# A change to a kernel

A Trainium2 kernel in raw Bass. Each change is traced through the code before it is run; then its result is given, and at the end why.

## The inputs

From the reference program:

~~~python
kernel_name = 'mk_xattn_ffn_d1_seqx_r8_f9c058'
~~~

The reference program's inputs, by name, type and shape:

~~~text
x: float32 [16, 56, 128]
ctx_1024: float32 [16, 1500, 128]
mask_BxSxS2_bf1: bool [16, 56, 1500]
L0_xattn_Wq: float32 [16, 128, 64]
L0_xattn_Wk: float32 [16, 128, 64]
L0_xattn_Wv: float32 [16, 128, 64]
L0_xattn_Wo: float32 [1024, 128]
L0_ffn_ln1_w: float32 [128]
L0_ffn_ln2_w: float32 [128]
L0_ffn_wq: float32 [128, 128]
L0_ffn_wk: float32 [128, 64]
L0_ffn_wv: float32 [128, 64]
L0_ffn_wo: float32 [128, 128]
L0_ffn_router_w: float32 [128, 8]
L0_ffn_w_gate: float32 [8, 128, 448]
L0_ffn_w_up: float32 [8, 128, 448]
L0_ffn_w_down: float32 [8, 448, 128]
~~~

## The kernel

This version passes the check below. Parts that the changes do not touch are left out, as marked.

~~~python
from contextlib import ExitStack
import concourse.bass as bass
from concourse import mybir
ALU = mybir.AluOpType
ACT = mybir.ActivationFunctionType
AX_X = mybir.AxisListType.X
F32 = mybir.dt.float32
F32R = mybir.dt.float32r
BF16 = mybir.dt.bfloat16
I32 = mybir.dt.int32
U8 = mybir.dt.uint8
B, SQ, D = 16, 56, 128
SK = 1500
H, DH = 16, 64
KT = 125
NT = SK // KT
HALF = H // 2 * SQ
# ... lines 18 to 21 left out
HA, DA, E, M = 16, 8, 8, 448
DUOS, WIDE = E // 2, 2 * M
MT = 128
NM = WIDE // MT
HSTEPS = DUOS * NM
STEPS = 2 * HSTEPS
HPAIRS = B // 4
MIDDLE, MH = M // MT, M % MT
LOW = 32
NA, LAG_E = 5, 4
RMS_EPS = 1e-6
SCALE_A = float(1.0 / DA ** 0.5)
PAIRS = B // 2
ROW2 = 64
ROWS = ROW2 + SQ
CH = 500
NCH = SK // CH
# ... lines 39 to 41 left out
RSQRT_SEED, NEWTON_STEPS = 0x5F3759DF, 3
HEADS_FOLD = 4
TILES, TR = 7, 128
MAIN, REST = 2 * SQ, 8
TILES_OF = (4, 3)
CHUNKS = TILES * NCH
# ... lines 48 to 58 stand in the diff
    free = NO_SCORES[1 if b == B - 2 else b % 2]
    return None if u in free else u - sum(v < u for v in free)
def completed(b, u):
    b, u = (b, u - 1) if u else (b - 1, UNITS - 1)
    d = chunk_at(b, u)
    if d is None or not 1 <= b + 1 < B:
        return None
    i, c = chunk(b + 1, d)
    return (b + 1, i) if c == NCH - 1 else None
EXP_NEXT, INVERT_NEXT, NORMALISE_NEXT = (11, 13, 16, 19), (13, 15, 18, 21), (14, 16, 19, 22)
EXP_OWN, INVERT_OWN, NORMALISE_OWN = (1, 4, 6), (3, 6, 8), (4, 7, 9)
EXP_LAST, INVERT_LAST = (0, 2, 4), (1, 3, 5)
SLOTS = 11
NP = 3
LAG = 2
V_TILES = 3
V_PIECES, VP = NT // V_TILES, V_TILES * D
# ... lines 76 to 82 stand in the diff
STATS_AT, NORM_AT, TURN_ROWS_AT, QK_AT, ROPE_AT, ROT_AT = 8, (10, 11, 13), 15, 18, 19, 20
VALUES_AT, KEYS_AT, ATTEND_AT, TAKE_ATT_AT, TURN_ATT_AT, WEIGH_AT = 2, 3, 8, (10, 12), (13, 15), 17
TAKE_AO_AT, OUT_AT = 18, 21
SETUP_AT = 8
ROOTS_0, SCALE_0, TURN_0, LOGITS_0, EXP_0, RANK_0, PICK_0, TURN_GATES_0 = (0, 1, 2, 4), 6, 8, 11, 13, (14, 15), 16, 19
# ... lines 88 to 96 left out
HH = HA // 2
GROUP = 32
def xattn_ffn_kernel(nc: bass.Bass, t, out):
    ctx, cross, folding = ExitStack(), ExitStack(), ExitStack()
    with ctx:
# ... lines 102 to 109 left out
        x_rows = kept("x_rows", [128, PAIRS, D])
        ident = kept("ident", [128, 128])
        stats = kept("stats", [128, PAIRS, 6])
        moments = kept("moments", [128, PAIRS, 2])
        nrm = kept("nrm", [128, 4, PAIRS])
# ... lines 115 to 120 left out
        z = kept("z", [128, PAIRS, D])
        pair_v, pair_y, pair_a = (kept(f"pair_{n}", [128, PAIRS, 2]) for n in "vya")
# ... lines 123 to 137 left out
        xnT = sb("xnT", [128, PAIRS, D])
# ... lines 139 to 156 left out
        w_vo = early("w_vo", [2 * DH, 2, 2, HEADS_FOLD, D])
        folding.close()
        o_pair = sb("o_pair", [D, H, 128])
        w_q = early("w_q", [2 * DH, 2, HEADS_FOLD, D])
        w_k = early("w_k", [2 * DH, 2, HEADS_FOLD, D])
        xn = early("xn", [128, PAIRS, D])
# ... lines 163 to 208 left out
        pT = [bank(f"pT{i}") for i in range(2)]
        misc = [bank(f"misc{i}") for i in range(2)]
        banks = scores + outT
        routes = ((scores[1], scores[0]), misc)
        s_x = sem("s_x")
        s_wqk, s_wvo, s_const = sem("s_wqk"), sem("s_wvo"), sem("s_const")
        s_set = sem("s_set")
# ... lines 216 to 220 left out
        s_fold = sem("s_fold")
        s_wqk2 = sem("s_wqk2")
        s_folded = sem("s_folded")
        s_xn = sem("s_xn")
        s_xT, s_xT_used = sem("s_xT"), sem("s_xT_used")
        s_raw_kT, s_raw_v = sem("s_raw_kT"), sem("s_raw_v")
        s_raw_mask = [sem(f"s_raw_mask{i}") for i in range(RAW_MASKS)]
        s_kT_hi, s_kT_lo, s_v_hi, s_v_lo = sem("s_kT_hi"), sem("s_kT_lo"), sem("s_v_hi"), sem("s_v_lo")
        s_bias = sem("s_bias")
        s_q, s_q_hi, s_q_lo = sem("s_q"), sem("s_q_hi"), sem("s_q_lo")
# ... lines 231 to 264 left out
        def query_parts(tile, pair, k, two):
            g, folded = FOLD_ORDER[k], misc[k % 2][:, 0:HEADS_FOLD * ROWS].rearrange("p (h n) -> p h n", n=ROWS)
            rows = folded[:, :, ROW2 * two:ROW2 * two + SQ]
            whole = HEADS_FOLD if g < 3 else 2
            parts = [(tile[:, 2 * g:2 * g + whole // 2, 0:MAIN].rearrange("p t (h n) -> p t h n", h=2),
                      rows[:, 0:whole, :].rearrange("p (t h) n -> p t h n", h=2))]
            if g == 3:
                parts.append((tile[:, :, MAIN:TR].rearrange("p t (h n) -> p h t n", h=2),
                              rows[:, 2:4, :].rearrange("p h (t n) -> p h t n", n=REST)))
            return parts
        def own_columns(tile):
# ... lines 276 to 287 stand in the diff
                if b:
                    sp.wait_ge(s_kT_lo, NCH * b)
                sp.dma_start(raw_kT[:], t["ctxT"][b]).then_inc(s_raw_kT, 16)
            def load_values(b):
                if b:
                    sp.wait_ge(s_v_lo, V_PIECES * b)
                sp.dma_start(raw_v[:], t["ctx"][b]).then_inc(s_raw_v, 16)
            def load_mask(n):
                if n >= RAW_MASKS:
                    sp.wait_ge(s_bias, n - RAW_MASKS + 1)
                sp.dma_start(raw_mask[n % RAW_MASKS][:], t["mask"][n]).then_inc(s_raw_mask[n % RAW_MASKS], 16)
# ... lines 299 to 304 left out
            for k, name in enumerate(("wvT", "wo")):
                sp.dma_start(w_vo[:, k], t[name]).then_inc(s_wvo, 16)
            load_keys(1)
            for n in range(RAW_MASKS + 2, TILES + RAW_MASKS + 1):
                load_mask(n)
            for n, w in attn_w.items():
                sp.dma_start(w[:], t[f"attn_{n}"]).then_inc(s_small, 16)
            for c, name in ((router, "router"), (ln_w, "ln_w"), (cos_t, "cos"), (sin_t, "sin"),
                            (head_sel, "head_sel"), (v_sel, "v_sel")):
                sp.dma_start(c[:], t[name]).then_inc(s_small, 16)
            sp.dma_start(att[:, 0:HH, :], t["causal"]).then_inc(s_small, 16)
            for b in range(B - 1):
                for k in range(TILES):
# ... lines 318 to 321 left out
                    if TILES * (b + 1) + RAW_MASKS + 1 + k < TILES * B:
                        load_mask(TILES * (b + 1) + RAW_MASKS + 1 + k)
            def load_up(e):
                sp.dma_start(up_raw[e][:], t["w_up"][e]).then_inc(s_up_raw[e], 16)
            def load_down(e):
                sp.dma_start(down_raw[e][:], t["w_down"][e]).then_inc(s_down_raw[e], 16)
            sp.wait_ge(s_masked, CHUNKS * B)
            load_up(0)
            sp.dma_start(rank_tri[:], t["rank_tri"]).then_inc(s_mixed, 16)
            sp.dma_start(expert_sel_f[:], t["expert_sel"]).then_inc(s_mixed, 16)
            sp.wait_ge(s_v_lo, V_PIECES * B)
            sp.wait_ge(s_pT, UNITS * (B - 1))
# ... lines 334 to 336 left out
            sp.wait_ge(s_y, PAIRS)
# ... lines 338 to 340 left out
            for c in range(2):
                sp.wait_ge(s_final, c + 1)
                for half in range(2):
                    sp.dma_start(out.rearrange("(t two) q d -> two q t d", two=2)[half][:, 4 * c:4 * c + 4],
                                 z[ROW2 * half:ROW2 * half + SQ, 4 * c:4 * c + 4, :]).then_inc(s_out, 16)
# ... lines 346 to 366 stand in the diff
                    pe.wait_ge(s_q_lo, 4 * pair + k - 1)
                elif pair >= 2 and k == 0:
                    pe.wait_ge(s_rope, 2 * (pair - 1))
                elif pair >= 2:
                    pe.wait_ge(s_twice, pair - 1)
                for i in range(HEADS_FOLD):
                    mm = nc.tensor.matmul(misc[k % 2][:, i * ROWS:(i + 1) * ROWS], a_w[:, HEADS_FOLD * g + i, :],
                                          xnT[:, pair, 0:ROWS], start=True, stop=True)
                mm.then_inc(s_q, 1)
            def score(b, d):
                (i, c), n = chunk(b, d), CHUNKS * b + d
                q, ks = b % 2, slice(c * CH, c * CH + CH)
                if i == 0:
                    pe.wait_ge(s_kT_lo, NCH * b + c + 1)
                if c == 0 and i % 2 == 0:
                    pe.wait_ge(s_q_lo, 4 * (b // 2) + min(i // 2 + 2, 4))
# ... lines 383 to 388 left out
            def turn(b, u):
                half, j, n = u // NT, u % NT, UNITS * b + u
                if j == 0:
                    pe.wait_ge(s_p, TILES * b + (TILES_OF[0], TILES)[half])
                if n >= 2:
                    pe.wait_ge(s_p_lo, n - 1)
                for i in range(TILES_OF[half]):
                    slot = (TILES * b + TILES_OF[0] * half + i) % SLOTS
                    mm = nc.tensor.transpose(pT[n % 2][0:KT, i * TR:(i + 1) * TR], p_rows[slot][:, j * KT:(j + 1) * KT],
                                             ident[:])
                mm.then_inc(s_pT, 1)
            def weigh(n):
                b, u = n // UNITS, n % UNITS
                half, j, w = u // NT, u % NT, n % NP
                vs, cols = slice(j * D, (j + 1) * D), TILES_OF[half] * TR
                o = outT[half][:, 0:cols]
                if u < NT and j % V_TILES == 0:
                    pe.wait_ge(s_v_lo, V_PIECES * b + j // V_TILES + 1)
# ... lines 407 to 412 left out
            def project(pair, k):
                if k == 0:
                    pe.wait_ge(s_o, 4 * (pair + 1))
                    pe.wait_ge(s_q_lo, 4 * min(pair + 2, PAIRS))
                    if pair:
                        pe.wait_ge(s_z, pair)
                for h in range(HEADS_OUT * k, HEADS_OUT * (k + 1)):
                    mm = nc.tensor.matmul(misc[0][0:ROWS, 0:D], o_pair[:, h, 0:ROWS], b_w[:, h, :],
                                          start=(h == 0), stop=(h == H - 1))
                if k == len(PROJECT_AT) - 1:
                    mm.then_inc(s_y, 1)
            def step(b):
                last = b == B - 1
# ... lines 426 to 448 left out
            def turn_rows(i):
# ... lines 450 to 452 left out
                nc.tensor.transpose(misc[1][:, 0:ROWS], zn[0:ROWS, :], ident[0:ROWS, 0:ROWS]).then_inc(s_hT, 1)
            def query_key(i):
# ... lines 455 to 458 left out
                for k, name in enumerate(("k", "q", "k_turned", "q_turned")):
                    mm = nc.tensor.matmul(misc[0][:, ROWS * k:ROWS * (k + 1)], attn_w[name][:], hT_pair[:],
                                          start=True, stop=True)
                mm.then_inc(s_qk, 1)
            def values(i):
                pe.wait_ge(s_twice, i + 1)
                pe.wait_ge(s_q_lo, 4 * min(i + 3, PAIRS))
                for two in range(2):
                    mm = nc.tensor.matmul(misc[1][0:2 * SQ, D * two:D * (two + 1)], hT_twice[:, two, :], attn_w["v"][:],
                                          start=True, stop=True)
                mm.then_inc(s_v, 1)
            def attend(i):
# ... lines 471 to 476 left out
                for two in range(2):
                    for c in range(2):
                        rows = slice(DH * c, DH * (c + 1))
                        mm = nc.tensor.matmul(misc[c][ROW2 * two:ROW2 * two + SQ, 0:HALF], batch(rot[rows, 1], two),
                                              k_heads[rows, two, :, :], start=False, stop=True)
                        if two == 1:
                            mm.then_inc(s_att, 1)
            def turn_attention(i, c):
                pe.wait_ge(s_att_exp, 2 * i + c + 1)
                for k in range(HH // 2):
                    hp = HH // 2 * c + k
                    mm = nc.tensor.transpose(misc[c][0:2 * SQ, ROWS * k:ROWS * (k + 1)], att[0:ROWS, 2 * hp:2 * hp + 2, :],
                                             ident[0:ROWS, 0:ROWS])
                mm.then_inc(s_attT, 1)
            def weigh_values(i):
# ... lines 492 to 501 left out
                for r in range(2):
                    for j in range(HH // 2):
                        mm = nc.tensor.matmul(misc[0][GROUP * j:GROUP * (j + 1), 128:128 + ROWS],
                                              v_ones[:, GROUP * r:GROUP * (r + 1)], attT[:, 2 * j + r, :],
                                              start=(r == 0), stop=(r == 1))
                        if r == 1:
                            mm.then_inc(s_ao, 1)
            def project_output(i):
                pe.wait_ge(s_aoT_sb, i + 1)
                nc.tensor.matmul(misc[0][0:ROWS, 0:D], aoT[:], attn_w["o"][:], start=True, stop=True).then_inc(s_wo, 1)
# ... lines 512 to 529 left out
            def turn_normal(c):
                if c == 0:
                    pe.wait_ge(s_masked, CHUNKS * B)
                for i in range(HPAIRS):
                    pe.wait_ge(s_zn2, HPAIRS * c + i + 1)
                    mm = nc.tensor.transpose(routes[c][1][:, 128 * i:128 * (i + 1)], z2[:, i, :], ident[:])
                mm.then_inc(s_h2, 1)
            def route(c):
                pe.wait_ge(s_h2_sb, c + 1)
                for i in range(HPAIRS):
                    mm = nc.tensor.matmul(routes[c][0][0:ROWS, E * i:E * i + E], hT[:, 128 * i:128 * i + ROWS],
                                          router[:], start=True, stop=True)
                mm.then_inc(s_logits, 1)
            def turn_gates(c):
                pe.wait_ge(s_gates, c + 1)
                for i in range(HPAIRS):
                    mm = nc.tensor.transpose((scores[1], misc[1])[c][0:E, 128 * i:128 * i + ROWS],
                                             gates[0:ROWS, HPAIRS * c + i, :], ident[0:ROWS, 0:ROWS])
                mm.then_inc(s_gT, 1)
# ... lines 549 to 580 left out
            def down(n):
# ... lines 582 to 592 left out
                for which, rows in parts:
                    w = E * half + 2 * e + which
                    first, last = m == (0, MIDDLE)[which], m == (MIDDLE, NM - 1)[which]
                    if first and w >= 2:
                        pe.wait_ge(s_gated, w - 1)
                    o = pT[which][:, 0:HALF]
                    nc.tensor.matmul(o, down_hi[e][rows, m, :], act_hi[n % NA][rows, :], start=first, stop=False)
                    nc.tensor.matmul(o, down_hi[e][rows, m, :], act_lo[n % NA][rows, :], start=False, stop=False)
                    mm = nc.tensor.matmul(o, down_lo[e][rows, m, :], act_hi[n % NA][rows, :], start=False, stop=last)
                mm.then_inc(s_down, 1)
            def turn_back(c):
                pe.wait_ge(*((s_moeT, 1), (s_sum, 2 * (E - 2)))[c])
                pe.wait_ge(s_gc_sb, 2 * E)
                for k in range(HPAIRS):
                    mm = nc.tensor.transpose(misc[c][0:ROWS, D * k:D * (k + 1)],
                                             moeT[:, 128 * (HPAIRS * c + k):128 * (HPAIRS * c + k) + ROWS], ident[:])
                mm.then_inc(s_moe, 1)
            def turn_last():
                pe.wait_ge(s_moeT, 2)
                pe.wait_ge(s_final, 1)
                for k in range(HPAIRS):
                    mm = nc.tensor.transpose(misc[0][0:ROWS, D * k:D * (k + 1)], hT[:, 128 * k:128 * k + ROWS], ident[:])
                mm.then_inc(s_moe, 1)
            def last_pair(n):
                i = PAIRS - 1
# ... lines 618 to 628 left out
                if n in TURN_ATT_L:
                    turn_attention(i, TURN_ATT_L.index(n))
                if n == WEIGH_L:
                    weigh_values(i)
                if n == OUT_L:
                    project_output(i)
                if n == TURN_1:
                    turn_normal(1)
                if n == LOGITS_1:
# ... lines 638 to 661 stand in the diff
                weigh(n)
            for n in range(STEPS + LAG_E):
                if n < STEPS:
                    inner(n)
                if n < E // 2:
# ... lines 667 to 679 left out
        def _(act):
            def take_weights(which, g):
                act.wait_ge(s_fold, len(banks) + g + 1 if which else FOLD_ORDER.index(g) + 1)
                rows = slice(HEADS_FOLD * g, HEADS_FOLD * (g + 1))
                if which:
                    nc.scalar.copy(b_w[:, rows, :], misc[g % 2][:]).then_inc(s_folded, 1)
                else:
                    nc.scalar.activation(a_w[:, rows, :], banks[g][:], ACT.Copy, scale=-SCALE).then_inc(s_folded, 1)
            def split_keys(b, c):
                if c == 0:
                    act.wait_ge(s_raw_kT, 16 * (b + 1))
                if b:
                    act.wait_ge(s_scores, CHUNKS * (b - 1) + last_use(b - 1, c) + 1)
                ks = slice(c * CH, (c + 1) * CH)
                nc.scalar.copy(kT_hi[:, ks], raw_kT[:, ks]).then_inc(s_kT_hi, 1)
            def split_values(b, c):
                if c == 0:
                    act.wait_ge(s_raw_v, 16 * (b + 1))
                if b:
                    act.wait_ge(s_pv, UNITS * b - NT + V_TILES * (c + 1))
                vs = slice(c * VP, (c + 1) * VP)
                nc.scalar.copy(v_hi[:, vs], raw_v[:, vs]).then_inc(s_v_hi, 1)
            def take_queries(pair, k):
                act.wait_ge(s_q, 4 * pair + k + 1)
                for two in range(2):
                    for part, (o, folded) in enumerate(query_parts(q_hi[two], pair, k, two)):
                        ins = nc.scalar.copy(o, folded)
                ins.then_inc(s_q_hi, 1)
            def exponentials(b, i):
                n = TILES * b + i
                act.wait_ge(s_min, n + 1)
                p = p_rows[n % SLOTS]
                nc.scalar.activation(p[:], p[:], ACT.Exp, scale=-1.0, bias=min_all[:, n:n + 1],
                                     accum_out=den[:, n:n + 1]).then_inc(s_exp, 1)
            def high_part(n):
# ... lines 715 to 718 left out
                nc.scalar.copy(p_hi[n % NP][:, 0:cols], pT[n % 2][0:KT, 0:cols]).then_inc(s_p_hi, 1)
            def take_output(b, half):
# ... lines 721 to 725 left out
                first, count, at = TILES_OF[0] * half, TILES_OF[half], ROW2 * (b % 2)
                rows = outT[half][:, 0:count * TR].rearrange("p (t n) -> p t n", n=TR)
                nc.scalar.copy(o_pair[:, 2 * first:2 * (first + count), at:at + SQ].rearrange("p (t h) n -> p t h n", h=2),
                               rows[:, :, 0:MAIN].rearrange("p t (h n) -> p t h n", h=2))
                nc.scalar.copy(o_pair[:, H - 2:H, at + REST * first:at + REST * (first + count)]
                               .rearrange("p h (t n) -> p t h n", n=REST),
                               rows[:, :, MAIN:TR].rearrange("p t (h n) -> p t h n", h=2)).then_inc(s_o, 1)
            def set_up():
                act.wait_ge(s_small, 16 * SMALL)
                nc.scalar.copy(causal[:], att[:, 0:HH, :]).then_inc(s_cast, 1)
                nc.scalar.copy(ident_b[:, 0:ROW2], ident[:, 0:ROW2]).then_inc(s_cast, 1)
                nc.scalar.copy(ident_b[:, ROW2:], ident[:, 0:SQ]).then_inc(s_cast, 1)
# ... lines 738 to 740 left out
            def take_turned(i):
                act.wait_ge(s_hT, i + 1)
                nc.scalar.mul(hT_pair[:], misc[1][:, 0:ROWS], ln_w[:, 0:1]).then_inc(s_hT_sb, 1)
                rows = misc[1][:, 0:2 * ROW2].rearrange("p (b n) -> p b n", n=ROW2)[:, :, 0:SQ]
                for k in range(2):
                    ins = nc.scalar.mul(hT_twice[:, :, SQ * k:SQ * (k + 1)], rows, ln_w[:, 0:1])
                ins.then_inc(s_twice, 1)
            def exponentials_a(i, c):
                act.wait_ge(s_att_sub, 2 * i + c + 1)
                part = att[0:ROWS, HH * c:HH * (c + 1), :]
                nc.scalar.activation(part, part, ACT.Exp, scale=SCALE_A).then_inc(s_att_exp, 1)
            def take_attT(i, c):
# ... lines 753 to 755 left out
                nc.scalar.copy(attT[:, HH // 2 * c:HH // 2 * (c + 1), :],
                               misc[c][0:2 * SQ, 0:HH // 2 * ROWS].rearrange("p (h n) -> p h n", n=ROWS)) \
# ... lines 758 to 770 left out
            def step(b):
                last = b == B - 1
                for u in range(UNITS):
# ... lines 774 to 776 left out
                    if u == NT + LAG:
                        take_output(b, 0)
                    if b and u in (0, 3):
                        split_values(b, 2 + u // 3)
                    if b == 1 and u == SETUP_AT:
# ... lines 782 to 791 stand in the diff
                            if at == u:
                                split_expert(e, k)
                        if u == SCALE_0:
                            scale_rows(0)
                        if u == TURN_0 + 1:
# ... lines 797 to 804 left out
                    if u in EXP_NEXT:
                        exponentials(b + 1, EXP_NEXT.index(u))
                    if u in KEYS_HIGH_AT[b % 2] and b < B - 2:
                        split_keys(b + 2, KEYS_HIGH_AT[b % 2].index(u))
                    if u in (18, 21):
                        split_values(b + 1, (u - 18) // 3)
                    if b % 2 == 0 and b < B - 2:
                        for k in range(len(FOLD_AT)):
                            if FOLD_AT[k] == u:
                                take_queries(b // 2 + 1, k)
            def split_expert(e, k):
                act.wait_ge((s_up_raw, s_up_raw, s_down_raw)[k][e], 16)
                if (e, k) == (1, 0):
                    act.wait_ge(s_p, TILES * B)
                if k < 2:
                    nc.scalar.copy(up_hi[e][:, k, :], up_raw[e][:, k, :]).then_inc(s_w_hi, 1)
                else:
                    nc.scalar.copy(down_hi[e][:], down_raw[e][:]).then_inc(s_w_hi, 1)
# ... lines 823 to 830 left out
            def high_normal(c):
                act.wait_ge(s_h2_sb, c + 1)
                nc.scalar.copy(h_hi[:, 512 * c:512 * c + 512], hT[:]).then_inc(s_h_hi, 1)
            def take_selection():
                act.wait_ge(s_mixed, 32)
                nc.scalar.copy(expert_sel[:], expert_sel_f[:]).then_inc(s_sel, 1)
            def exponentials_g(c):
                act.wait_ge(s_lmax, c + 1)
                part = routes[c][0][0:ROWS, 0:HPAIRS * E].rearrange("p (t e) -> p t e", e=E)
                nc.scalar.activation(gates[0:ROWS, HPAIRS * c:HPAIRS * (c + 1), :], part, ACT.Exp).then_inc(s_lexp, 1)
                nc.scalar.activation(part, part, ACT.Exp).then_inc(s_lexp, 1)
            def take_gateT(c):
# ... lines 843 to 845 left out
                nc.scalar.copy(gateT[0:E, 512 * c:512 * c + 512].rearrange("p (b n) -> p b n", n=128)[:, :, 0:ROWS],
                               (scores[1], misc[1])[c][0:E, :].rearrange("p (b n) -> p b n", n=128)[:, :, 0:ROWS]) \
                    .then_inc(s_gT_hi, 1)
            def take_gates(w):
                act.wait_ge(s_gc, w + 1)
                if w == 0:
                    act.wait_ge(s_v_lo, V_PIECES * B)
                if w >= E:
                    act.wait_ge(s_gated, w - E + 1)
                nc.scalar.copy(gate_cols[w % E][:], (pT, misc)[w // E][w % 2][0:MT, 0:HALF]).then_inc(s_gc_sb, 1)
            def silu_of(n):
# ... lines 857 to 859 left out
                nc.scalar.activation(silu[n % NA][:], banks[n % 2][0:MT, 0:HALF], ACT.Silu).then_inc(s_silu, 1)
            def high(n):
# ... lines 862 to 864 left out
                nc.scalar.copy(act_hi[n % NA][:], act_f[n % NA][:]).then_inc(s_act_hi, 1)
            def last_pair(n):
                i = PAIRS - 1
# ... lines 868 to 872 left out
                if n in TURN_ATT_L:
                    take_attT(i, TURN_ATT_L.index(n))
# ... lines 875 to 878 left out
                if n == EXP_1:
                    exponentials_g(1)
                if n == TURN_GATES_1:
                    take_gateT(1)
            for g in FOLD_ORDER:
# ... lines 884 to 902 stand in the diff
            for n in range(STEPS + 1):
                if n < STEPS:
                    silu_of(n)
                if n >= 1:
                    high(n - 1)
# ... lines 908 to 917 left out
        def _(dve):
            nc.vector.memset(x_rows[:], 0.0).then_inc(s_set, 1)
# ... lines 920 to 937 left out
            def variances(first, end):
                then(*[nc.vector.bn_aggr(moments[:, i, :], stats[:, i, :]) for i in range(first, end)])
                then(nc.vector.tensor_scalar(nrm[:, 0, first:end], moments[:, first:end, 1], LN_EPS, None, ALU.add))
            dve.wait_ge(s_x, 32)
            then(*[nc.vector.bn_stats(stats[:, i, :], x_rows[:, i, :]) for i in range(PAIRS)])
            variances(0, PAIRS)
            rsqrt(nrm[:, 0, :], nrm[:, 1, :], nrm[:, 2, :])
# ... lines 945 to 960 stand in the diff
                    for (o, folded), (high, _) in zip(query_parts(q_lo[two], pair, k, two),
                                                      query_parts(q_hi[two], pair, k, two)):
                        ins = nc.vector.tensor_tensor(o, folded, high, ALU.subtract)
                ins.then_inc(s_q_lo, 1)
            def mask_scores(b, d):
                (i, c), g = chunk(b, d), CHUNKS * b + d
                n, mask, at = TILES * b + i, g // NCH, g % NCH * CH
                dve.wait_ge(s_scores, g + 1)
                if g % NCH == 0:
# ... lines 970 to 976 stand in the diff
                nc.vector.tensor_tensor_reduce(out=p_rows[n % SLOTS][:, c * CH:(c + 1) * CH], in0=scores[g % 2][0:TR, 0:CH],
                                               in1=bias_rows[mask % MASKS][:, at:at + CH], scale=1.0, scalar=BIG / 2,
                                               op0=ALU.add, op1=ALU.min, accum_out=min_part[:, n, c:c + 1]) \
# ... lines 980 to 986 stand in the diff
                n = TILES * b + i
                dve.wait_ge(s_exp, n + 1)
                nc.vector.reciprocal(inv[:, n:n + 1], den[:, n:n + 1]).then_inc(s_inv, 1)
            def low_part(n):
                cols = TILES_OF[n % UNITS // NT] * TR
                dve.wait_ge(s_p_hi, n + 1)
                nc.vector.tensor_tensor(p_lo[n % NP][:, 0:cols], pT[n % 2][0:KT, 0:cols], p_hi[n % NP][:, 0:cols],
                                        ALU.subtract).then_inc(s_p_lo, 1)
            def add_output(pair):
                dve.wait_ge(s_y, pair + 1)
                rows = x_rows[0:ROWS, pair, :]
                nc.vector.tensor_tensor(rows, misc[0][0:ROWS, 0:D], rows, ALU.add).then_inc(s_y_add, 1)
# ... lines 999 to 1003 left out
            def refine(v, y, a, done):
# ... lines 1005 to 1007 left out
                if done is None:
                    then(ins)
                else:
                    ins.then_inc(done, 1)
            def second_norm(c, part):
                v, a = (routes[c][0][:, 448 + 4 * k:448 + 4 * k + HPAIRS] for k in range(2))
                pairs = slice(HPAIRS * c, HPAIRS * (c + 1))
                y = inv_rms[:, pairs]
                if part == 0:
                    dve.wait_ge(s_square, HPAIRS * (c + 1))
                    then(nc.vector.tensor_scalar(v, mean_sq[:, pairs], 1.0 / D, RMS_EPS, ALU.mult, ALU.add))
                    rsqrt_seed(v, y, a)
                else:
                    refine(v, y, a, s_root if part == NEWTON_STEPS else None)
# ... lines 1022 to 1062 left out
            def low_gateT(c):
                dve.wait_ge(s_gT_hi, c + 1)
                cols = slice(512 * c, 512 * c + 512)
                rows = lambda w: w.rearrange("p (b n) -> p b n", n=128)[:, :, 0:ROWS]
                nc.vector.tensor_tensor(rows(gateT[LOW:LOW + E, cols]), rows((scores[1], misc[1])[c][0:E, :]),
                                        rows(gateT[0:E, cols]), ALU.subtract).then_inc(s_gT_lo, 1)
# ... lines 1069 to 1128 left out
            def take_ao(i):
                if i:
                    dve.wait_ge(s_wo, i)
                nc.vector.tensor_tensor(aoT[:], misc[0][:, 0:ROWS], att_inv[:], ALU.mult).then_inc(s_aoT_sb, 1)
            def add_attention(i):
                dve.wait_ge(s_wo, i + 1)
                dve.wait_ge(s_zn, 2 * (i + 1))
                nc.vector.tensor_tensor(z[0:ROWS, i, :], misc[0][0:ROWS, 0:D], z[0:ROWS, i, :], ALU.add).then_inc(s_z, 1)
# ... lines 1137 to 1161 left out
            def step(b):
                last = b == B - 1
                for u in range(UNITS):
                    low_part(UNITS * b + u)
                    tile, d = completed(b, u), chunk_at(b, u)
                    if tile is not None:
                        join_minima(*tile)
                    if d is not None and not last:
                        mask_scores(b + 1, d)
                    if u == PROJECT_AT[-1] and b % 2 == 0 and b:
                        add_output(b // 2 - 1)
# ... lines 1173 to 1179 stand in the diff
                        continue
                    if u in INVERT_NEXT:
                        invert(b + 1, INVERT_NEXT.index(u))
                    if b % 2 == 0 and b < B - 2:
# ... lines 1184 to 1202 stand in the diff
                v, a = (misc[1][:, 448 + 4 * k:450 + 4 * k] for k in range(2))
                y, var = pair_y[:, i, :], moments[:, i, 1:2]
                if part == 0:
                    then(nc.vector.tensor_scalar(v[:, 0:1], var, 1.0, LN_EPS, ALU.mult, ALU.add),
                         nc.vector.tensor_scalar(v[:, 1:2], var, 1.0 + RMS_EPS, LN_EPS * RMS_EPS, ALU.mult, ALU.add))
# ... lines 1208 to 1210 left out
                if part == NEWTON_STEPS:
                    dve.wait_ge(s_hT, i)
                    for o, k in ((zn[:], 1), (z[:, i, :], 0)):
                        nc.vector.tensor_scalar(o, x_rows[:, i, :], moments[:, i, 0:1], pair_y[:, i, k:k + 1],
# ... lines 1215 to 1220 left out
            def activate(n):
# ... lines 1222 to 1225 left out
                nc.vector.tensor_tensor(act_f[n % NA][:], banks[2 + n % 2][0:MT, 0:HALF], silu[n % NA][:], ALU.mult) \
                    .then_inc(s_actf, 1)
            def gate_expert(w):
                half, x = w // E, w % E
                n = HSTEPS * half + x // 2 * NM + (MIDDLE, NM - 1)[x % 2]
                total = moeT[:, 512 * half:512 * half + 512].rearrange("p (b n) -> p b n", n=ROW2)[:, :, 0:SQ]
                own = pT[w % 2][:, 0:HALF].rearrange("p (b n) -> p b n", n=SQ)
# ... lines 1233 to 1235 left out
                if x == 0:
                    dve.wait_ge(s_moe_set, 1)
                    nc.vector.tensor_tensor(total, own, gate, ALU.mult).then_inc(s_gated, 1)
                    return
                if w == 2 * E - 1:
                    dve.wait_ge(s_h_lo, 2)
                    dve.wait_ge(s_logits, 2)
                    last = hT[:].rearrange("p (b n) -> p b n", n=ROW2)[:, :, 0:SQ]
                    nc.vector.tensor_tensor(last, own, gate, ALU.mult).then_inc(s_moeT, 1)
# ... lines 1245 to 1249 left out
                nc.vector.tensor_tensor(gated[:].rearrange("p (b n) -> p b n", n=SQ), own, gate, ALU.mult).then_inc(s_gated, 1)
# ... lines 1251 to 1253 left out
            def add_residue(c):
                dve.wait_ge(s_z, HPAIRS * (c + 1))
                dve.wait_ge(s_y_add, HPAIRS * (c + 1))
                rows = slice(HPAIRS * c, HPAIRS * (c + 1))
                nc.vector.tensor_tensor(z[0:ROWS, rows], z[0:ROWS, rows], x_rows[0:ROWS, rows], ALU.add).then_inc(s_res, 1)
            def add_experts(c, bank, done):
                rows = z[0:ROWS, HPAIRS * c:HPAIRS * (c + 1), :]
                nc.vector.tensor_tensor(rows, bank[0:ROWS, :].rearrange("p (t n) -> p t n", n=D), rows, ALU.add) \
                    .then_inc(done, 1)
            def last_pair(n):
# ... lines 1264 to 1301 left out
                if n in RESIDUE:
                    add_residue(RESIDUE.index(n))
                if n == ADD_BACK:
                    dve.wait_ge(s_res, 1)
                    dve.wait_ge(s_moe, 1)
                    add_experts(0, misc[0], s_final)
            add_attention(PAIRS - 2)
            for n in range(STEPS + LAG_E + 1):
                if n < STEPS:
                    activate(n)
                if n == STEPS + LAG_E:
                    dve.wait_ge(s_res, 2)
                    dve.wait_ge(s_moe, 2)
                    add_experts(1, misc[1], s_most)
# ... lines 1316 to 1324 left out
            add_experts(1, misc[0], s_final)
        @block.gpsimd
        def _(pool):
            def split_values(b, c):
                pool.wait_ge(s_v_hi, V_PIECES * b + c + 1)
                vs = slice(c * VP, (c + 1) * VP)
# ... lines 1331 to 1336 stand in the diff
                    .then_inc(s_kT_lo, 1)
            def mask_bias(n):
                pool.wait_ge(s_raw_mask[n % RAW_MASKS], 16 * (n // RAW_MASKS + 1))
                if n >= MASKS:
                    pool.wait_ge(s_masked, NCH * (n - MASKS + 1))
                nc.gpsimd.tensor_scalar(bias_rows[n % MASKS][:], raw_mask[n % RAW_MASKS][:], -BIG, BIG, ALU.mult, ALU.add) \
                    .then_inc(s_bias, 1)
# ... lines 1344 to 1353 left out
            def roots(i, part):
                v, y, a = pair_v[:, i, :], pair_y[:, i, :], pair_a[:, i, :]
                if part == 0:
# ... lines 1357 to 1361 left out
            def normal_rows(i):
# ... lines 1363 to 1365 left out
                for o, k in ((zn[:], 1), (z[:, i, :], 0)):
                    nc.gpsimd.tensor_scalar(o, x_rows[:, i, :], moments[:, i, 0:1], pair_y[:, i, k:k + 1],
# ... lines 1368 to 1373 left out
            def keys_by_head(i):
                pool.wait_ge(s_rot, i + 1)
                shape = [D, 2, HH, SQ]
                keys = rot[:, 0, :].rearrange("p (b n) -> p b n", n=ROW2)[:, :, 0:SQ]
                nc.gpsimd.tensor_tensor(k_heads[:], keys.unsqueeze(2).to_broadcast(shape),
                                        head_sel[:].unsqueeze(1).unsqueeze(3).to_broadcast(shape), ALU.mult).then_inc(s_kh, 1)
            def self_attention(b, u):
                i = b // 2 - 1
                if b % 2 == 0:
                    if u in NORM_AT:
                        roots(i, NORM_AT.index(u))
# ... lines 1385 to 1388 left out
                elif u == KEYS_AT:
                    keys_by_head(i)
            def step(b):
                n = TILES * (b + 1)
                for u in range(UNITS):
                    d = chunk_at(b, u)
                    if d is not None and d % NCH == 0 and n + d // NCH + 1 < TILES * B:
                        mask_bias(n + d // NCH + 1)
# ... lines 1397 to 1407 stand in the diff
                    if u == 19:
                        split_values(b + 1, 0)
                    if u in KEYS_LOW_AT[b % 2] and b < B - 2:
                        split_keys(b + 2, KEYS_LOW_AT[b % 2].index(u))
                    if b >= 2:
                        self_attention(b, u)
            for tile in (v_heads, v_ones):
                nc.gpsimd.memset(tile[:], 0.0).then_inc(s_clear, 1)
# ... lines 1416 to 1429 stand in the diff
                split_values(B - 1, c)
            normalise(TILES * B - 3)
            split_values(B - 1, V_PIECES - 1)
            self_attention(B - 1, KEYS_AT)
            for n in range(TILES * B - 2, TILES * B):
# ... lines 1435 to 1440 left out
            def low_normal(c):
                pool.wait_ge(s_h_hi, c + 1)
                cols = slice(512 * c, 512 * c + 512)
# ... lines 1444 to 1450 left out
            pool.wait_ge(s_masked, CHUNKS * B)
# ... lines 1452 to 1458 left out
            last = PAIRS - 1
            for n in range(STEPS):
                low(n)
                if n == 1:
                    pool.wait_ge(s_y, PAIRS)
                    nc.gpsimd.memset(moeT[:], 0.0).then_inc(s_moe_set, 1)
                if n == QK_L:
                    rotated(last)
                if n == VALUES_L:
                    keys_by_head(last)
# ... lines 1469 to 1489 left out
def kernel(x, ctx_1024, mask_BxSxS2_bf1, L0_xattn_Wq, L0_xattn_Wk, L0_xattn_Wv, L0_xattn_Wo, L0_ffn_ln1_w,
# ... lines 1491 to 1498 left out
    rows = np.concatenate([np.tile(np.arange(SQ), (TILES, 2)),
# ... lines 1500 to 1537 left out
~~~

## The check

Each version is built for the chip and then run in the instruction-level simulator with its race detector on. The run must end, and the outputs must be finite and agree with the reference within bounds. A version can fail by a data race, a semaphore race, a deadlock, NaN or inf, wrong values, a read of memory that it has not written, or a refusal by the build. The simulator fills memory that was never written with NaN and refuses most reads of bytes that still belong to an earlier tile.

## Change 1, to the kernel above

~~~diff
--- before.py
+++ after.py
@@ -48,11 +48,11 @@
 UNITS = 2 * NT
 FIRST, SECOND = 4 * NCH, 3 * NCH
 def chunk(b, d):
-    if b == 0:
+    if b == 0 and d < FIRST:
         return d // NCH, d % NCH
     return (d % 4, d // 4) if d < FIRST else (4 + (d - FIRST) % 3, (d - FIRST) // 3)
 def last_use(b, c):
-    return CHUNKS - NCH + c if b == 0 else FIRST + 3 * c + 2
+    return FIRST + 3 * c + 2
 NO_SCORES = ((21, 22, 23), (8, 15, 17))
 KEYS_HIGH_AT, KEYS_LOW_AT = ((15, 18), (17, 21)), ((16, 20), (18, 22))
 def chunk_at(b, u):
@@ -76,7 +76,7 @@
 RAW_MASKS, MASKS = 3, 3
 FOLD_ORDER = (3, 0, 1, 2)
 FOLD_AT = (21, 21, 22, 23)
-QUERIES_AT, QUERIES_SPLIT_AT = {5: 3}, {1: 2, 5: 3}
+QUERIES_AT, QUERIES_SPLIT_AT = {1: 3}, {0: 2, 2: 3}
 WEIGHTS_FOLD_AT = (9, 12, 15, 18)
 PROJECT_AT = (4, 5, 6, 7)
 HEADS_OUT = H // len(PROJECT_AT)
@@ -276,12 +276,13 @@
             return tile.rearrange("p (x n) -> p x n", n=2 * DA)[:, 0:4:3, :]
         @block.sync
         def _(sp):
-            sp.wait_ge(s_set, 1)
-            for half in range(2):
-                sp.dma_start(x_rows[ROW2 * half:ROW2 * half + SQ, :, :],
-                             t["x"].rearrange("(t two) q d -> two q t d", two=2)[half]).then_inc(s_x, 16)
             for part, loaded in enumerate((s_wqk, s_wqk2)):
                 sp.dma_start(w_q[:, part], t["wqT"][:, part]).then_inc(loaded, 16)
+                if part == 0:
+                    sp.wait_ge(s_set, 1)
+                    for half in range(2):
+                        sp.dma_start(x_rows[ROW2 * half:ROW2 * half + SQ, :, :],
+                                     t["x"].rearrange("(t two) q d -> two q t d", two=2)[half]).then_inc(s_x, 16)
                 sp.dma_start(w_k[:, part], t["wkT"][:, part]).then_inc(loaded, 16)
             sp.dma_start(ident[:], t["ident"]).then_inc(s_const, 16)
             def load_keys(b):
@@ -346,21 +347,31 @@
             sp.wait_ge(s_out, 64)
         @block.tensor
         def _(pe):
-            def fold_weights(which, g):
+            def fold_outputs(g):
                 part, rows = g in (1, 2), slice(DH * (g >= 2), DH * (g >= 2) + DH)
-                w1, w2 = (w_vo[:, 0], w_vo[:, 1]) if which else (w_q, w_k)
-                if which:
-                    pe.wait_ge(s_wvo, 32)
-                    pe.wait_ge(s_q_lo, 4)
-                    if g >= 2:
-                        pe.wait_ge(s_folded, len(banks) + g - 1)
-                else:
-                    pe.wait_ge((s_wqk, s_wqk2)[part], 32)
-                o = misc[g % 2] if which else banks[g]
+                pe.wait_ge(s_wvo, 32)
+                pe.wait_ge(s_q_lo, 4)
+                if g >= 2:
+                    pe.wait_ge(s_folded, len(banks) + g - 1)
                 for k in range(HEADS_FOLD):
-                    mm = nc.tensor.matmul(o[:, k * D:(k + 1) * D], w1[rows, part, k, :], w2[rows, part, k, :],
-                                          start=True, stop=True)
+                    mm = nc.tensor.matmul(misc[g % 2][:, k * D:(k + 1) * D], w_vo[rows, 0, part, k, :],
+                                          w_vo[rows, 1, part, k, :], start=True, stop=True)
                 mm.then_inc(s_fold, 1)
+            def fold_two(ga, gb):
+                part = ga in (1, 2)
+                pe.wait_ge((s_wqk, s_wqk2)[part], 32)
+                for k in range(HEADS_FOLD):
+                    for g in (ga, gb):
+                        rows = slice(DH * (g >= 2), DH * (g >= 2) + DH)
+                        mm = nc.tensor.matmul(banks[g][:, k * D:(k + 1) * D], w_q[rows, part, k, :], w_k[rows, part, k, :],
+                                              start=True, stop=True)
+                        if k == HEADS_FOLD - 1:
+                            mm.then_inc(s_fold, 1)
+            def turn_x(first, end):
+                for i in range(first, end):
+                    pe.wait_ge(s_xn, i + 1)
+                    mm = nc.tensor.transpose(pT[i // 4][:, (i % 4) * D:(i % 4) * D + D], xn[:, i, :], ident[:])
+                mm.then_inc(s_xT, 1)
             def fold_queries(pair, k):
                 g = FOLD_ORDER[k]
                 if k >= 2:
@@ -638,24 +649,24 @@
                     route(1)
                 if n == TURN_GATES_1:
                     turn_gates(1)
-            for g in FOLD_ORDER:
-                fold_weights(0, g)
+            fold_two(*FOLD_ORDER[0:2])
+            fold_two(*FOLD_ORDER[2:4])
             pe.wait_ge(s_const, 16)
-            for i in range(PAIRS):
-                pe.wait_ge(s_xn, i + 1)
-                mm = nc.tensor.transpose(pT[i // 4][:, (i % 4) * D:(i % 4) * D + D], xn[:, i, :], ident[:])
-                if i % 4 == 3:
-                    mm.then_inc(s_xT, 1)
+            turn_x(0, 1)
+            pe.wait_ge(s_xT_used, 1)
+            for k in range(2):
+                pe.wait_ge(s_folded, k + 1)
+                fold_queries(0, k)
+            turn_x(1, 4)
+            turn_x(4, PAIRS)
             pe.wait_ge(s_folded, len(banks))
-            pe.wait_ge(s_xT_used, 2)
-            for k in range(3):
-                fold_queries(0, k)
+            fold_queries(0, 2)
             for d in range(CHUNKS):
                 score(0, d)
                 if d in QUERIES_AT:
                     fold_queries(0, QUERIES_AT[d])
                 if d in WEIGHTS_FOLD_AT:
-                    fold_weights(1, WEIGHTS_FOLD_AT.index(d))
+                    fold_outputs(WEIGHTS_FOLD_AT.index(d))
             for b in range(B):
                 step(b)
             for n in range(UNITS * B - LAG, UNITS * B):
@@ -782,10 +793,10 @@
                         set_up()
                     if b >= 2:
                         self_attention(b, u)
-                    if b and u == 0 and not last:
+                    if u == 0 and not last:
                         split_keys(b + 1, NCH - 1)
                     own = EXP_LAST if last else EXP_OWN
-                    if b and u in own:
+                    if u in own:
                         exponentials(b, 4 + own.index(u))
                     if last:
                         for (e, k), at in SPLIT_0.items():
@@ -884,19 +895,24 @@
                 take_weights(0, g)
             for c in range(NCH):
                 split_keys(0, c)
-            for k in range(3):
-                take_queries(0, k)
+                if c < 2:
+                    take_queries(0, c)
+            for half in range(2):
+                act.wait_ge(s_xT, half + 2)
+                pairs = slice((1, 4)[half], (4, PAIRS)[half])
+                nc.scalar.copy(xnT[:, pairs, :], pT[half][:, D * (1 - half):4 * D]).then_inc(s_xT_used, 1)
+            take_queries(0, 2)
+            split_values(0, 0)
+            take_queries(0, 3)
+            exponentials(0, 0)
+            for k in range(1, V_PIECES):
                 split_values(0, k)
-            split_values(0, V_PIECES - 1)
-            for i in range(TILES):
-                if NCH * i + 2 in QUERIES_AT:
-                    take_queries(0, QUERIES_AT[NCH * i + 2])
-                if i == TILES - 1:
-                    for c in range(NCH):
-                        split_keys(1, c)
-                exponentials(0, i)
-                if NCH * i in WEIGHTS_FOLD_AT:
-                    take_weights(1, WEIGHTS_FOLD_AT.index(NCH * i))
+                exponentials(0, k)
+            take_weights(1, 0)
+            for g in range(1, len(WEIGHTS_FOLD_AT)):
+                take_weights(1, g)
+                if g >= 2:
+                    split_keys(1, g - 2)
             for b in range(B):
                 step(b)
             take_output(B - 1, 1)
@@ -945,16 +961,14 @@
             for i in range(PAIRS):
                 nc.vector.tensor_scalar(xn[:, i, :], x_rows[:, i, :], moments[:, i, 0:1], nrm[:, 1, i:i + 1],
                                         ALU.subtract, ALU.mult).then_inc(s_xn, 1)
-            for half in range(2):
-                dve.wait_ge(s_xT, half + 1)
-                nc.vector.tensor_copy(xnT[:, 4 * half:4 * half + 4, :], pT[half][:]).then_inc(s_xT_used, 1)
+                if i == 2:
+                    dve.wait_ge(s_xT, 1)
+                    nc.vector.tensor_copy(xnT[:, 0, :], pT[0][:, 0:D]).then_inc(s_xT_used, 1)
             def split_first_keys(b, c):
                 dve.wait_ge(s_kT_hi, NCH * b + c + 1)
                 ks = slice(c * CH, (c + 1) * CH)
                 nc.vector.tensor_tensor(kT_lo[:, ks], raw_kT[:, ks], kT_hi[:, ks], ALU.subtract) \
                     .then_inc(s_kT_lo, 1)
-            for c in range(NCH):
-                split_first_keys(0, c)
             def split_queries(pair, k):
                 dve.wait_ge(s_q_hi, 4 * pair + k + 1)
                 for two in range(2):
@@ -970,7 +984,7 @@
                     dve.wait_ge(s_bias, mask + 1)
                 if c == 0:
                     if n in (7, 8, 9, 10):
-                        dve.wait_ge(s_xT, 2)
+                        dve.wait_ge(s_xT, 3)
                     if n >= SLOTS:
                         before = n - SLOTS
                         dve.wait_ge(s_pT, UNITS * (before // TILES) + (NT if before % TILES < TILES_OF[0] else UNITS))
@@ -980,7 +994,7 @@
                     .then_inc(s_masked, 1)
             def join_minima(b, i):
                 n = TILES * b + i
-                done = NCH * i + NCH if b == 0 else (FIRST - 4 + i if i < 4 else CHUNKS - TILES + i) + 1
+                done = NCH * i + NCH if b == 0 and i < 4 else (FIRST - 4 + i if i < 4 else CHUNKS - TILES + i) + 1
                 dve.wait_ge(s_masked, CHUNKS * b + done)
                 nc.vector.tensor_reduce(min_all[:, n:n + 1], min_part[:, n, :], AX_X, ALU.min).then_inc(s_min, 1)
             def invert(b, i):
@@ -1173,7 +1187,7 @@
                     if b >= 2:
                         self_attention(b, u)
                     own = INVERT_LAST if last else INVERT_OWN
-                    if b and u in own:
+                    if u in own:
                         invert(b, 4 + own.index(u))
                     if last:
                         first_half(u)
@@ -1184,19 +1198,21 @@
                         for k in range(len(FOLD_AT)):
                             if FOLD_AT[k] == u:
                                 split_queries(b // 2 + 1, k)
-            for k in range(2):
-                split_queries(0, k)
+            for c in range(2):
+                split_first_keys(0, c)
+                split_queries(0, c)
+            split_first_keys(0, 2)
             for d in range(CHUNKS):
                 mask_scores(0, d)
                 if d in QUERIES_SPLIT_AT:
                     split_queries(0, QUERIES_SPLIT_AT[d])
-                if d % NCH == NCH - 1:
-                    join_minima(0, d // NCH)
-                    if d > NCH:
-                        invert(0, d // NCH - 1)
-            for c in range(NCH):
+                i, c = chunk(0, d)
+                if c == NCH - 1:
+                    join_minima(0, i)
+                if NCH < d <= FIRST + NCH and d % NCH == NCH - 1:
+                    invert(0, d // NCH - 1)
+            for c in range(2):
                 split_first_keys(1, c)
-            invert(0, TILES - 1)
             for b in range(B):
                 step(b)
             def normal_rows(i, part):
@@ -1331,6 +1347,8 @@
                 nc.gpsimd.tensor_tensor(v_lo[:, vs], raw_v[:, vs], v_hi[:, vs], ALU.subtract) \
                     .then_inc(s_v_lo, 1)
             def split_keys(b, c):
+                if b == 1:
+                    pool.wait_ge(s_kT_lo, NCH * b + c)
                 pool.wait_ge(s_kT_hi, NCH * b + c + 1)
                 ks = slice(c * CH, (c + 1) * CH)
                 nc.gpsimd.tensor_tensor(kT_lo[:, ks], raw_kT[:, ks], kT_hi[:, ks], ALU.subtract) \
@@ -1397,11 +1415,11 @@
                     if b == 0 and u == 2:
                         pool.wait_ge(s_folded, 2 * len(scores + outT))
                         nc.gpsimd.memset(o_pair[:, :, SQ:ROW2], 0.0).then_inc(s_o_set, 1)
-                    if b and u == 1:
+                    if u == 1:
                         split_keys(b + 1, NCH - 1)
                     if b and u in (1, 4, 7):
                         split_values(b, (u + 2) // 3)
-                    if b and u in NORMALISE_OWN:
+                    if u in NORMALISE_OWN:
                         normalise(n - 3 + NORMALISE_OWN.index(u))
                     if u in NORMALISE_NEXT:
                         normalise(n + NORMALISE_NEXT.index(u))
@@ -1416,14 +1434,11 @@
             pool.wait_ge(s_xn, PAIRS)
             for n in range(MASKS):
                 mask_bias(n)
-            for c in range(V_PIECES):
-                split_values(0, c)
-            for i in range(TILES):
-                if i + 3 < TILES:
-                    mask_bias(i + 3)
-                elif i == TILES - 3:
-                    mask_bias(TILES)
+            for i in range(TILES_OF[0]):
+                split_values(0, i)
+                mask_bias(i + 3)
                 normalise(i)
+            mask_bias(TILES)
             for b in range(B - 1):
                 step(b)
             for c in range(1, V_PIECES - 1):
~~~

### Trace

1. The hunks in order.
 - `chunk`, `last_use`: batch 0's tiles 4 to 6 now run chunk-major; affects score, mask, minimum and key release order.
 - `QUERIES_AT`, `QUERIES_SPLIT_AT`: places of query groups 2 and 3 in batch 0.
 - SP: `w_q` part 0 goes before the `s_set` wait and the `x_rows` loads.
 - PE helpers: `fold_outputs` (misc), `fold_two` (banks, `s_fold`), `turn_x` (pT, `s_xT`).
 - PE set-up: pair 0 turned first, queries 0 and 1 early, then pairs 1-3 and 4-7.
 - ACT step: `split_keys(1, 2)` and tiles 4-6's exponentials now also at b=0. ACT set-up: two `xnT` copies, new order.
 - DVE: copies only `xnT[:, 0]`; `s_xT` wait 2 becomes 3; `join_minima` count; invert in step 0; keys (1,0),(1,1) only.
 - Pool: `split_keys` with b == 1 waits on `s_kT_lo`; step 0 takes keys (1,2) and normalises 4-6; set-up reordered.

2. SP. Does any wait count change? `s_wqk` still receives w_q and w_k part 0, 32 in all, and `s_x` two loads, 32. `s_set` still precedes the x loads, so they follow the memset. Closed by `pe.wait_ge((s_wqk, s_wqk2)[part], 32)`.

3. `fold_two(3, 0)`: part = 3 in (1,2) = 0; both g=3 and g=0 belong to part 0. `fold_two(1, 2)`: part 1 for both. Rows: g=3 64:128, g=0 0:64; g=1 0:64, g=2 64:128, matching the old formula. Do two row tiles meet in one PSUM bank? They write `banks[3]` and `banks[0]`, then `banks[1]` and `banks[2]`, always different banks. The last k increments ga, then gb, so `s_fold` 1,2,3,4 stand for 3,0,1,2. The Trainium skill states that matmuls complete in program order (TensorE page), so ACT's `FOLD_ORDER.index(g) + 1` is right.

4. Turning x. PE transposes pair 0 to `pT[0][:, 0:D]`, `s_xT`=1. DVE after i=2 waits for 1, copies, `s_xT_used`=1. PE waits `s_xT_used` >= 1 before anything else, so `turn_x(1, 4)` writing the same bank cannot meet DVE's read. DVE needs PE at i=2 while PE needs only `s_xn` 1, `s_const` and the weights: no cycle. `turn_x(1,4)` gives 2, `turn_x(4,8)` gives 3. ACT half 0 waits 2 and copies `pT[0][:, D:4D]`, 384 columns, to pairs 1:4; half 1 waits 3 and copies `pT[1][:, 0:4D]`, 512 columns, to pairs 4:8. PE writes `pT[1]` while ACT reads `pT[0]`: different banks. ACT may read PSUM and write SBUF.

5. Can `s_xT_used` >= 1 be met by ACT? ACT's increments need `s_xT` >= 2, issued by PE after that wait. Closed.

6. PE no longer waits for `s_xT_used` >= 2. Who orders `fold_queries(1, 0)`'s read of `xnT[:, 1]` after ACT's copy? score(0,6), i=2, waits `s_q_lo` >= 3; that comes from `split_queries(0,2)`, waiting `s_q_hi` >= 3, from ACT's `take_queries(0, 2)`, behind both copies on ACT's FIFO. Its increment rides a later engine instruction. `fold_queries(1, ...)` comes in step 0, after that.

7. Next use of pT: turn(0,0) waits `s_p` >= 4, hence exponentials(0,3) on ACT after the copies. No write meets the reads.

8. Queries of pair 0. fold k=0 waits `s_folded` 1 (g=3), k=1 waits 2 (g=0); `misc[0]`, `misc[1]`. k=2 uses g=1 after `s_folded` 4 and `s_q_lo` >= 1, so `misc[0]` is drained. After score(0,1), k=3 waits `s_q_lo` >= 2. DVE splits 0 and 1 before masking, 2 after mask 0, 3 after mask 2. ACT runs take 0, 1, the xnT copies, take 2, values, take 3, with no need of masks. score(0,0) asks `s_q_lo` 2, score(0,6) 3, score(0,12) 4: all reached. The new score(0,14), tile 6, asks min(5,4)=4. No cycle.

9. Chunk order for b=0: d=12,13,14 give (4,0),(5,0),(6,0); d=18,19,20 give c=2. `last_use` gives 14, 17, 20, the true last readers of c=0,1,2 among all 21 chunks. `join_minima` for i=4: 21-7+4+1=19, i=6: 21; the DVE loop joins them at d=18 to 20. i<4 uses 3i+3. Inverts fire at d=5,8,11,14 for tiles 0-3; `d <= 15` excludes 17 and 20.

10. Does the mask follow? `mask_scores` indexes by `g // NCH` and `g % NCH * CH`, so the host must pack batch 0's mask rows in chunk order. That packing is left out. Batches b >= 1 already use the same packed indexing with the interleaved branch, and `chunk` sits at module level where the packing can call it. The printed lines show no contradiction; it stays open as a residual risk.

11. Set-up liveness. Pool: i=0 split_values(0,0), mask_bias(3) (masked>=3), normalise(0) (`s_inv` 1, DVE d=5). i=1: mask_bias(4) needs masked 6, used at d=12. i=2: mask_bias(5), masked 9, used at d=15, behind normalise(1) (d=8). i=3: mask_bias(6), masked 12, behind normalise(2) (d=11), used at d=18. mask_bias(7) needs masked 15, behind normalise(3) (d=14). ACT: values k precede exponentials k, which need `s_min` k+1 at d=3k+2. Every dependence points backwards.

12. Output weights. PE at d=15 needs `s_folded` 5: ACT `take_weights(1,0)` after exponentials(0,3), whose minimum comes at d=11. At d=18 it needs 6, from `take_weights(1,1)` on `s_fold` 6 (d=12). ACT then takes g=2, `split_keys(1,0)` on `s_scores` 15, g=3 on `s_fold` 8 (d=18), `split_keys(1,1)` on `s_scores` 18. None waits on something behind itself. The total of `s_folded` stays 8.

13. Keys of batch 1. DVE makes `s_kT_lo` 4 and 5. ACT at u=0 of step 0 splits c=2 on `s_scores` 21. Could Pool's increment satisfy a wait meant for DVE's? Pool waits `s_kT_lo` >= 3+2=5 before its own, so 6 is always Pool's. `load_keys(2)` waits 6, so the raw buffer is free of all readers. score(1,8), the first c=2 chunk, waits 6; Pool does this at u=1.

14. Step 0: exponentials 4,5,6 at u=1,4,6; inverts at 3,6,8; normalises at 4,7,9 with n-3=4,5,6. turn(0,12) waits `s_p` 7, reached at Pool u=9. Pool's earlier needs: mask_bias(8) masked 18, (9) 21, (10) 24, the last from DVE u=2. Slots 4-6 are not reused until later tiles. SP's load_mask(10) waits `s_bias` 8, the end of Pool's set-up. Closed.

15. Overlays: `xn` is an early tile. Slots 7-10 now wait `s_xT` >= 3, all transposes. Tiles 0-6 follow `s_scores`, whose scores follow all transposes in PE order. `kT_lo`, `q_hi` and `q_lo` are now written possibly before the last transposes of `xn`; should one lie over it, this would race. The allocation lines are left out; only the waits of `p_rows` slots 7-10 name `s_xT`, which suggests those slots hold the overlay.

16. Weighing. No printed line produces a fault. The riskiest new access is PE's read of `xnT[:, 1]` written by ACT, closed by the `s_q_lo` wait chain of step 6. Unseen mask packing and overlays remain as smaller risks. The forecast is a pass.

Verdict before the run: it passes the check (chance of passing: 83 in 100).

### Result

The version passed the check. It also gave the right result on a Trainium2 chip.

## Why change 1 passed

A near version failed with a semaphore race:

~~~text
SemaphoreRace: PE (I-560) waits for semaphore $123 s_kT_lo >= 4, which can be met by DVE (I-9443) (incremented it to 4) and also by Pool (I-12407) (incremented it to 6): on hardware the wait may pass after either.
~~~

From that version to this one:

~~~diff
--- before.py
+++ after.py
@@ -1348,4 +1348,6 @@
                     .then_inc(s_v_lo, 1)
             def split_keys(b, c):
+                if b == 1:
+                    pool.wait_ge(s_kT_lo, NCH * b + c)
                 pool.wait_ge(s_kT_hi, NCH * b + c + 1)
                 ks = slice(c * CH, (c + 1) * CH)
~~~

The riskiest spot is `s_kT_lo` for batch 1. DVE now lowers only pieces 0 and 1 (`for c in range(2): split_first_keys(1, c)`), raising the count from 3 to 4 and 5. Pool lowers piece 2 in step 0 at u=1.

Pool's other wait, `s_kT_hi` >= 6, proves that ACT's three copies are done, not that DVE's two subtractions are. ACT makes piece 2 once 21 scores are finished, while DVE may still be masking chunk 20 before its own subtractions. Without the added lines Pool's increment may arrive first, and score(1,0)'s wait for 4 could pass with `kT_lo` piece 0 unwritten.

The near version's message says this: PE's wait `s_kT_lo >= 4` can be met by DVE (I-9443) or by Pool (I-12407). The guard `pool.wait_ge(s_kT_lo, NCH * b + c)` is 3 + 2 = 5, so both DVE increments precede Pool's and the sixth is always Pool's.

For b >= 2 Pool alone does the key subtractions, so no guard is needed. The deciding rule comes from the message: a wait must not be satisfiable by an increment that it does not count and that is ordered neither after the wait nor after the increments that it counts. The result reports a correct run on the chip as well. A chip run of the near version is not run.

The trace in hindsight. Step 13 decided it: it recounted 4 and 5 from DVE and Pool's wait for 5.

Step 14 is false in "the last from DVE u=2". At Pool's u=9, `mask_bias(11)` comes before the third normalise and waits `s_masked` 27, reached at DVE u=5. That needs no turn of the second half, so it is still no cycle.

Step 15 is false in "only the waits of `p_rows` slots 7-10 name `s_xT`": the ACT copies wait `half + 2` and DVE waits 1.

Steps 10 and 15 rested on left-out lines, the mask packing and the allocations, with step 15 guessing where the overlay lies. The pass settles step 15's doubt for these inputs; step 11 also leaned on the unprinted `normalise`.

To carry over. When a change splits the increments of one counting semaphore between two engines and a wait counts only the first engine's, check that the second engine's increments are ordered after the first engine's, for example by a wait on that same semaphore for the first engine's full count, or after the waits that count the first engine's. A wait on the shared input's semaphore does not order the two.
